# A change to a kernel

A Trainium2 kernel in raw Bass. Each change is traced through the code before it is run; then its result is given, and at the end why.

## The inputs

From the reference program:

~~~python
kernel_name = 'mk_gps_d1_gnn_r8_0a5db4'
~~~

The reference program's inputs, by name, type and shape:

~~~text
x: float32 [1250, 1024]
src: int32 [40000]
dst: int32 [40000]
L0_gnn_W_self0: float32 [1024, 1024]
L0_gnn_W_neigh0: float32 [1024, 1024]
L0_gnn_b0: float32 [1024]
L0_gnn_W_self1: float32 [1024, 1024]
L0_gnn_W_neigh1: float32 [1024, 1024]
L0_gnn_b1: float32 [1024]
L0_mix_Wq: float32 [1024, 1024]
L0_mix_Wk: float32 [1024, 1024]
L0_mix_Wv: float32 [1024, 1024]
L0_mix_proj: float32 [1024, 256]
L0_ffn_Wq: float32 [4, 1024, 1024]
L0_ffn_bq: float32 [4, 1024]
L0_ffn_Wk: float32 [4, 1024, 1024]
L0_ffn_bk: float32 [4, 1024]
L0_ffn_Wv: float32 [4, 1024, 1024]
L0_ffn_bv: float32 [4, 1024]
L0_ffn_Wg1: float32 [1024, 128]
L0_ffn_bg1: float32 [128]
L0_ffn_Wg2: float32 [128, 4]
L0_ffn_bg2: float32 [4]
L0_ffn_Wo: float32 [1024, 1024]
L0_ffn_bo: float32 [1024]
~~~

## The kernel

This version passes the check below. Parts that the changes do not touch are left out, as marked.

~~~python
import concourse.bass as bass
from concourse import mybir
from contextlib import ExitStack
class Count:
    def __init__(self):
        self.n, self.turn, self.per = 0, None, 0
    def add(self):
        self.n += 1
        return self.n if self.turn is None else self.turn * self.per + self.n
    def enter(self, turn, per):
        self.turn, self.per, self.start = turn, per, self.n
    def leave(self, turns):
        assert self.n - self.start == self.per, (self.n - self.start, self.per)
# ... lines 14 to 20 stand in the diff
    u32 = mybir.dt.uint32
    ALU, ACT, AX = mybir.AluOpType, mybir.ActivationFunctionType, mybir.AxisListType
    ds = bass.ds
    R, D = x.shape
    T = 125
    NT = R // T
    KB = D // 128
# ... lines 28 to 33 left out
    PB = PF_ // 128
    DW = 32
    NW = -(-R // DW)
    AW = NW * DW
    KW = NT * DW
    NE = fWq.shape[0]
    H, HD = 16, 64
    WQ = 256
    NQ = D // WQ
    CH = [(0, 418), (418, 416), (834, 416)]
    CM = CH[0][1]
# ... lines 45 to 55 left out
    SCH = [(0, 512), (512, 512), (1024, R - 1024)]
    SCALE = 0.125
    FAST_MAX = 4096.0
    assert R == NT * T and E == ET * T and ET == NG * GE and NW % 2 == 0
    ctx = ExitStack()
    with ctx:
        def sb(name, shape, dt=f32):
            return ctx.enter_context(nc.sbuf_tensor(name, shape, dt))
        def sem(name):
            return ctx.enter_context(nc.semaphore(name))
        ident = sb("ident", [128, 128])
# ... lines 67 to 73 stand in the diff
        st6 = sb("st6", [T, 2, 6])
        mv = sb("mv", [T, 8])
        stat = sb("stat", [T, NT, 2])
        zcol = sb("zcol", [T, 2])
        qkvb = sb("qkvb", [128, 3 * KB])
        pooled = sb("pooled", [128, NT, KB])
        pool8 = sb("pool8", [128, KB])
        gate = sb("gate", [1, 64])
        gidx = sb("gidx", [1, 8], u32)
        gidxf = sb("gidxf", [1, 8])
        hid = sb("hid", [128, 1])
        wsel = sb("wsel", [128, 2])
# ... lines 86 to 92 stand in the diff
        def at(name, shape, dt, offset):
            return nc.alloc_sbuf_tensor_at(name, shape, dt, offset=base_at + offset)
        XTh = at("XTh", [128, KB, R], f32r, 0)
        XTl = at("XTl", [128, KB, R], f32r, 40000)
        o = 80000
        Wst = at("Wst", [128, 2, KB // 2, WQ], f32, o)
        o += 8192
        Wh = [at(f"Wh{i}", [128, KB, WQ], f32r, o + 8192 * i) for i in range(2)]
        Wl = [at(f"Wl{i}", [128, KB, WQ], f32r, o + 16384 + 8192 * i) for i in range(2)]
        o += 32768
        G0 = o
# ... lines 104 to 106 left out
        iotw = at("iotw", [128, NW], f32, 18016)
        pcol = at("pcol", [128, 2], f32, 18176)
        gmm = at("gmm", [NG, 2], f32, 18208)
        cond = at("cond", [NG, 3, NW], f32, 18240)
        bnd = at("bnd", [NW, 2], f32, 18720)
        brow = at("brow", [1, 4, NW], f32, 18752)
        K0 = G0 + 77088
        slo = at("slo", [T, ET], f32, K0)
        key = at("key", [T, ET], f32, K0 + 1280)
        iot = at("iot", [128, KW], f16, K0 + 2560)
        tk = at("tk", [128, NW], f32, K0 + 3200)
        zw = at("zw", [T, 128], bf16, K0 + 3360)
        bint = at("bint", [1, 2, NW], i32, K0 + 3616)
# ... lines 120 to 126 stand in the diff
        Mkl = at("Mkl", [128, KB, PF_], f32r, G0 + 24576)
        L = G0 + 32768
        prh = at("prh", [128, KB, PF_], f32r, L)
        prl = at("prl", [128, KB, PF_], f32r, L + 8192)
        prf = at("prf", [128, KB, PF_], f32, L + 16384)
        xs = at("xs", [T, 2, D], f32, L + 24576)
        xn = at("xn", [T, 2, D], f32, L + 32768)
        xnh = [at(f"xnh{i}", [T, D], f32r, L + 4096 * i) for i in range(2)]
        xnl = [at(f"xnl{i}", [T, D], f32r, L + 8192 + 4096 * i) for i in range(2)]
        kph = at("kph", [T, 2, PF_], f32r, L + 16384)
        kpl = at("kpl", [T, 2, PF_], f32r, L + 18432)
        qph = at("qph", [128, PB, R], f32r, L)
        qpl = at("qpl", [128, PB, R], f32r, L + 10016)
# ... lines 140 to 143 left out
        kvh = at("kvh", [128, PB, D], f32r, G0 + 16384)
        kvl = at("kvl", [128, PB, D], f32r, G0 + 24576)
        xr = at("xr", [T, 2, D], f32, G0)
        bt2 = at("bt2", [T, 2, 512], f32, G0 + 8192)
        b1B = at("b1B", [T, D], f32, G0 + 12288)
# ... lines 149 to 170 stand in the diff
        KH = [at(f"KH{i}", [128, R], f32r, QK0[i]) for i in range(HB)]
        QS = [at(f"QS{i}", [128, R], f32r, QK0[i] + 5024) for i in range(HB)]
        KM = [at(f"KM{i}", [HD + 2, R], f32r, QK0[i] + 10048) for i in range(HB)]
        QM = [at(f"QM{i}", [HD + 2, R], f32r, QK0[i] + 15072) for i in range(HB)]
# ... lines 175 to 182 left out
        x2r = at("x2r", [T, 4, WQ], f32, V0)
        ot = at("ot", [T, 4, WQ], f32, V0 + 4096)
        boB = at("boB", [T, D], f32, V0 + 8192)
        ps = ctx.enter_context(nc.psum_tensor("ps", [128, 8 * 512], f32))
        def bank(i, p=128, n=512, c=0):
            return ps[0:p, 512 * i + c:512 * i + c + n]
        names = ["Mq", "Mk", "GT", "QP", "KV", "NUM", "Y0", "S0", "HT", "Y1", "S1", "X2", "Q", "K", "V", "O"]
        tiles = [KB, KB, 4, PB * 3, 4 * PB, 2 * NT, 4 * NT, 3 * KB, 3 * KB, 4 * NT, 4 * NT, 2 * NT, 3 * KB, 3 * KB,
                 4 * NT, 4 * NT]
        split = {"Mq", "Mk", "GT", "KV", "Y0", "Y1", "Q", "K", "V"}
        N, HI, STORED = {}, {}, {}
        n = h = 0
        st = 16
        for name, m in zip(names, tiles):
            N[name], HI[name], STORED[name] = n, h, st
            n += m
# ... lines 199 to 205 stand in the diff
        SIZE = dict(zip(names, tiles))
        def slot_free(ph, u, i):
            k = ORDER.index(ph)
            before = 0 if k == 0 else N[ORDER[k - 1]] + SIZE[ORDER[k - 1]] * (3 + u) // 4
# ... lines 210 to 213 left out
        WIN_Y0 = list(range(2, 2 * NT, 3))
        NS0 = NW // 2 - len(WIN_Y0)
        WIN_S0 = [list(range(j * NS0 // 12, (j + 1) * NS0 // 12)) for j in range(12)]
        assert len(WIN_Y0) % 2 == 0 and NS0 % 2 == 0
        WRDY = {k: 4 * i for i, k in enumerate(["Mq", "Mk", "Y0", "S0", "Y1", "S1", "Q", "K", "V", "O"])}
# ... lines 219 to 233 left out
        s_done = sem("s_done")
        s_st = [sem(f"s_st{k}") for k in range(4)]
        s_dve = sem("s_dve")
# ... lines 237 to 240 left out
        s_bnd = sem("s_bnd")
        s_oh = sem("s_oh")
        s_ohfree = sem("s_ohfree")
        s_win = sem("s_win")
# ... lines 245 to 250 stand in the diff
        s_x = [sem(f"s_x{k}") for k in range(2)]
        s_xn = sem("s_xn")
        s_xg = sem("s_xg")
        s_xh = sem("s_xh")
# ... lines 255 to 270 left out
        s_bt = [sem(f"s_bt{k}") for k in range(2)]
        s_b1 = sem("s_b1")
        s_y0 = [sem(f"s_y0{k}") for k in range(2)]
        s_s0 = [sem(f"s_s0{k}") for k in range(2)]
# ... lines 275 to 282 stand in the diff
        s_x2n = sem("s_x2n")
        s_pool = sem("s_pool")
        s_gmm = sem("s_gmm")
        s_ghid = sem("s_ghid")
# ... lines 287 to 312 left out
        def _(sp):
            for k in range(4):
                sp.sem_inc(s_st[k], 16)
# ... lines 316 to 326 left out
            for t in range(NT + 1):
                if t < NT:
                    if t >= 2:
                        sp.wait_ge(s_done, 4 + N["NUM"] + 2 * (t - 1))
                    sp.dma_start(xr[:, t % 2, :], xt[t, :, :]).then_inc(s_xr[t % 2], 16)
                if t >= 1:
                    for c in range(2):
                        sp.wait_ge(s_done, 4 + N["NUM"] + 2 * (t - 1) + c + 1)
                        sp.dma_start(base[(t - 1) * T:t * T, 512 * c:512 * c + 512], bt2[:, c, :])\
                          .then_inc(s_bt[c], 16)
            def store_cols(ph, outs, tb, per_quarter_blocks=2):
                with sp.Fori(0, 2) as i:
                    for j in range(12):
                        u, b, c = j // 6, j // 3 % 2, j % 3
                        c0, cn = CH[c]
                        slot = (N[ph] + j) % 4
                        sp.wait_ge(s_done, i * 12 + (4 + N[ph] + j + 1))
                        for o_, t_ in zip(outs, tb):
                            dst_ = o_[ds(i * 512 + (2 * u + b) * 128, 128), c0:c0 + cn]
                            sp.dma_start(dst_, t_[:, slot, 0:cn]).then_inc(s_st[slot], 16)
            def store_rows(ph, outs, tb):
                with sp.Fori(0, 2) as i:
                    for j in range(2 * NT):
                        u, t = j // NT, j % NT
                        slot = (N[ph] + j) % 4
                        sp.wait_ge(s_done, i * (2 * NT) + (4 + N[ph] + j + 1))
                        for o_, t_ in zip(outs, tb):
                            sp.dma_start(o_[t * T:(t + 1) * T, ds(i * 512 + u * WQ, WQ)], t_[0:T, slot, 0:WQ])\
                              .then_inc(s_st[slot], 16)
            def stored(ph_next):
                for k in range(4):
                    sp.wait_ge(s_st[k], STORED[ph_next])
            store_rows("Y0", [y0hi, y0lo], y0t)
            store_cols("S0", [s0T], [s0t])
            sp.wait_ge(s_winev, 2 + NW)
            sp.dma_start(adj.rearrange("(b p) d -> p b d", p=T), adjr[:, :, :].bitcast(f32)).then_inc(s_adj, 16)
            stored("HT")
            y0v = [a.rearrange("(s p) c -> p s c", p=T) for a in (y0hi, y0lo)]
            for blk in range(KB):
# ... lines 366 to 370 left out
                for c, (c0, cn) in enumerate(CH):
                    m = 3 * blk + c
                    if m >= 2:
                        sp.wait_ge(s_zt, m - 1)
                    elif m == 0:
# ... lines 376 to 395 stand in the diff
                    if t >= 2:
                        sp.wait_ge(s_acc, N["X2"] + 2 * (t - 1))
                    sp.dma_start(adt[t % 2][:, :, :].bitcast(f32), adv[:, :, t * T:(t + 1) * T])\
                      .then_inc(s_at[t % 2], 16)
                    if t >= 2:
                        sp.wait_ge(s_done, 4 + N["X2"] + 2 * (t - 1))
                    sp.dma_start(b2[:, t % 2, :], base[t * T:(t + 1) * T, :]).then_inc(s_b2[t % 2], 16)
                if t >= 1:
                    sp.wait_ge(s_done, 4 + N["X2"] + 2 * t)
                    sp.dma_start(x2d[(t - 1) * T:t * T, :], x2s[:, (t - 1) % 2, :]).then_inc(s_x2[(t - 1) % 2], 16)
                if t == 0:
                    sp.dma_start(wg1[:, :, :], Wg1.rearrange("(k p) n -> p k n", p=128)).then_inc(s_gw, 16)
                    sp.dma_start(wg2[:, :], Wg2).then_inc(s_gw, 16)
                    sp.dma_start(bgr[:, 0:NE], bg2.rearrange("(a n) -> a n", a=1)).then_inc(s_gw, 16)
                    with nc.allow_non_contiguous_dma(reason="one small column layout"):
                        sp.dma_start(bg1c[:, :], bg1.rearrange("(p a) -> p a", a=1)).then_inc(s_gw, 16)
            sp.wait_ge(s_acc, N["Q"])
            for k_, b_ in enumerate((fbq, fbk, fbv)):
                sp.dma_start(b3[:, k_, :], b_).then_inc(s_eb, 16)
            store_cols("Q", [qhi, qlo], ot2)
            store_cols("K", [khi, klo], ot2)
            store_rows("V", [vhi, vlo], ot2)
            stored("V")
            def load_qk(h):
                k, rows = h % HB, slice(h * HD, (h + 1) * HD)
                for d_, a_ in ((KH[k][0:HD], khi), (KH[k][HD:128], khi), (QS[k][0:HD], qhi), (QS[k][HD:128], qlo),
                               (KM[k][0:HD], klo), (QM[k][0:HD], qhi)):
                    sp.dma_start(d_.bitcast(f32), a_[rows, :]).then_inc(s_qk[k], 16)
            def load_v(h):
                k, cols = h % 2, slice(h * HD, (h + 1) * HD)
                for d_, a_ in ((VS[k][:, :, 0:HD], vhi), (VL[k][:, :, :], vlo)):
# ... lines 427 to 442 left out
            sp.dma_start(boB[:, :], bo.partition_broadcast(T)).then_inc(s_bo, 16)
            store_rows("O", [out], [ot])
            for k in range(4):
                sp.wait_ge(s_st[k], ST_END)
            sp.wait_ge(s_x2[0], 16 * (NT // 2))
            sp.wait_ge(s_x2[1], 16 * (NT // 2))
        @block.gpsimd
        def _(g):
# ... lines 451 to 455 left out
            g.affine_select(out=ident[:, :], in_=ident[:, :], compare_op=ALU.not_equal, fill=1.0,
                            base=0, pattern=[[-1, 128]], channel_multiplier=1).then_inc(s_const, 1)
            imp = dict(allow_small_or_imprecise_dtypes=True)
            g.iota(iot[:, :], pattern=[[1, KW]], base=0, channel_multiplier=0, **imp).then_inc(s_const, 1)
            g.iota(tk[:, :], pattern=[[KW, NW]], base=0, channel_multiplier=0, **imp).then_inc(s_const, 1)
            g.iota(iotw[:, :], pattern=[[1, NW]], base=0, channel_multiplier=0, **imp).then_inc(s_const, 1)
            g.iota(iot4[:, :], pattern=[[1, NE]], base=0, channel_multiplier=0, **imp).then_inc(s_const, 1)
            g.iota(pcol[:, 0:1], pattern=[[0, 1]], base=NG, channel_multiplier=-1, **imp).then_inc(s_const, 1)
            g.iota(pcol[:, 1:2], pattern=[[0, 1]], base=1, channel_multiplier=1, **imp).then_inc(s_const, 1)
# ... lines 465 to 506 left out
            g.wait_ge(s_wready, 2 * WRDY["Y0"] + 2)
            for j in range(4):
                if j:
                    g.wait_ge(s_wt, 4 * j)
                g.dma_start(wst_rows, mWv[j * WQ:(j + 1) * WQ, :].rearrange("(e p) n -> p e n", p=128))\
                 .then_inc(s_wv, 16)
            g.wait_ge(s_wt, 16)
            quarters("Y0", W_neigh0, 8)
            quarters("S0", W_self0, 12)
            quarters("Y1", W_neigh1, 16)
            quarters("S1", W_self1, 20)
            g.wait_ge(s_gate, 1)
            e1 = g.value_load(gidx[0:1, 0:1], min_val=0, max_val=NE - 1)
            e2 = g.value_load(gidx[0:1, 1:2], min_val=0, max_val=NE - 1)
            def expert_load(q, kh):
                wv = (fWq, fWk, fWv)[q // 4].rearrange("e (k p) n -> p e k n", p=128)
                for a, e in enumerate((e1, e2)):
                    g.dma_start(wst2[:, kh, a, :, :], wv[:, ds(e, 1), 4 * kh:4 * kh + 4, q % 4 * WQ:(q % 4 + 1) * WQ]
# ... lines 525 to 530 stand in the diff
                    if kh == 0:
                        g.wait_ge(s_acc, slot_free("QKV"[q // 4], q % 2, q % 4 // 2))
                    gp[0] += 1
                    split_half(wst2[:, kh, 0, :, :], q % 2, kh, gp[0])
                    if q < 11:
                        g.wait_ge(s_wready, 2 * WRDY["Q"] + 2 + 2 * q + kh + 1)
                        expert_load(q + 1, kh)
            g.wait_ge(s_acc, N["O"])
            for k in range(4):
                g.wait_ge(s_st[k], STORED["O"])
# ... lines 541 to 547 left out
            def odd_lows(i, hh):
                for q in range(UN):
                    n = hh * UN + q
                    if q % 2:
                        cn = CH[q // NT][1]
# ... lines 553 to 563 left out
        def _(act):
            act.sem_inc(s_winev, 2)
            act.sem_inc(s_ex, 2)
            own = Count()
            def order(ins):
                ins.then_inc(s_act, 1)
                act.wait_ge(s_act, own.add())
            def highs(ph, loops, per, dst_of, bias_of=None, p=128, cols=None, slots=0, uses=0, after=None):
                with act.Fori(0, loops) as i:
                    for j in range(per):
                        slot = (N[ph] + j) % 4
                        n_ = cols(j)
                        wait_apart(act, s_acc, i * per + (N[ph] + j + 1))
                        if uses:
                            wait_apart(act, s_st[slot], i * (uses * per // 4) + (STORED[ph] + uses * (j // 4)))
                        b_ = bias_of(i, j) if bias_of else 0.0
                        act.activation(dst_of(i, j).bitcast(f32r) if uses else dst_of(i, j), bank(slot, p, n_),
                                       ACT.Identity if bias_of else ACT.Copy, bias=b_).then_inc(s_hi, 1)
                        if after:
                            after(i, j)
            def window_out(w, u):
                wait_apart(act, s_win, w + 1)
                act.copy(adjr[:, :, ds(w * DW, DW)].bitcast(f32),
                         bank(4 + u, T, KW).rearrange("p (b d) -> p b d", d=DW)).then_inc(s_winev, 1)
# ... lines 588 to 592 left out
            def feature_exp(m, p, n_):
                act.wait_ge(s_elm, m + 1)
                act.activation(elm[0:p, m % 2, 0:n_], elm[0:p, m % 2, 0:n_], ACT.Exp).then_inc(s_ele, 1)
# ... lines 596 to 634 left out
            for j in range(4):
# ... lines 636 to 641 left out
                for b in range(PB):
                    m = PB * j + b
                    act.wait_ge(s_acc, N["KV"] + m + 1)
                    act.copy(kvh[:, b, j * WQ:(j + 1) * WQ], bank((N["KV"] + m) % 4, 128, WQ)).then_inc(s_hi, 1)
            for k in range(2):
                act.wait_ge(s_bt[k], 16 * NT)
            def y0_windows(i, j):
                if j in WIN_Y0:
                    k = WIN_Y0.index(j)
                    window_out(act.snap(i * len(WIN_Y0) + k), k % 2)
            highs("Y0", 2, 2 * NT, lambda i, j: y0t[0][0:T, (N["Y0"] + j) % 4, 0:WQ], p=T, cols=lambda j: WQ, uses=32,
                  after=y0_windows)
            act.wait_ge(s_done, 4 + N["S0"])
            for k in range(4):
                act.wait_ge(s_st[k], STORED["S0"])
            with act.Fori(0, 2) as i:
                for j in range(12):
                    slot, cn = (N["S0"] + j) % 4, CH[j % 3][1]
                    wait_apart(act, s_acc, i * 12 + (N["S0"] + j + 1))
                    wait_apart(act, s_st[slot], i * 48 + (STORED["S0"] + 16 * (j // 4)))
                    act.copy(s0t[:, slot, 0:cn], bank(slot, 128, cn)).then_inc(s_done, 1)
                    for k in WIN_S0[j]:
                        window_out(act.snap(i * NS0 + (2 * len(WIN_Y0) + k)), k % 2)
            for m in range(3 * KB):
                c0, cn = CH[m % 3]
# ... lines 667 to 677 stand in the diff
                transposed_hi(slice(t * T, (t + 1) * T), lambda b: 2 * (NT + t) + b + 1)
            act.wait_ge(s_gmm, 1)
            act.wait_ge(s_gw, 16 * 4)
            act.activation(hid[:, :], bank(6, 128, 1), ACT.Relu, bias=bg1c[:, 0:1]).then_inc(s_ghid, 1)
            act.wait_ge(s_pool, 2)
            act.activation(gate[:, 33:34], gate[:, 32:33], ACT.Exp).then_inc(s_ghid, 1)
            for k in range(2):
                act.wait_ge(s_x2[k], 16 * (NT // 2))
            for a, ph in enumerate(("Q", "K")):
                highs(ph, 2, 12, lambda i, j: ot2[0][:, (N[ph] + j) % 4, 0:CH[j % 3][1]],
                      bias_of=lambda i, j: qkvb[:, ds(i * 4 + (KB * a + j // 3), 1)], cols=lambda j: CH[j % 3][1], uses=32)
            highs("V", 2, 2 * NT, lambda i, j: ot2[0][0:T, (N["V"] + j) % 4, 0:WQ], p=T, cols=lambda j: WQ, uses=32)
# ... lines 690 to 694 left out
            def output_hi(i, k):
                h, (c0, cn) = k // 3, CH[k % 3]
# ... lines 697 to 699 left out
                act.activation(XTh[rows, ds(blk, 1), c0:c0 + cn].rearrange("p a n -> p (a n)"), OB[k % 2][rows, 0:cn],
                               ACT.Identity, bias=qkvb[rows, ds(blk + 2 * KB, 1)]).then_inc(s_ao, 1)
            def heads(i, last):
                for n in range(HB * UN):
                    h, q = n // UN, n % UN
                    c, j = q // NT, q % NT
                    cn = CH[c][1]
# ... lines 707 to 729 left out
            with act.Fori(0, 2) as i:
                for j in range(2 * NT):
                    slot, u, t = (N["O"] + j) % 4, j // NT, j % NT
                    act.wait_ge(s_done, i * (2 * NT) + (N["O"] + j + 1))
                    act.dma_start(x2r[:, slot, :], x2d[t * T:(t + 1) * T, ds(i * 512 + u * WQ, WQ)])\
                       .then_inc(s_x2r[slot], 16)
        @block.vector
        def _(dve):
            v_ = nc.vector
            dve.sem_inc(s_done, 4)
            dve.sem_inc(s_el[0], 2)
            dve.sem_inc(s_ob, 2)
            own = Count()
            def order(ins):
                ins.then_inc(s_dve, 1)
                dve.wait_ge(s_dve, own.add())
# ... lines 746 to 752 left out
            v_.tensor_copy(sf, raw[:, 0, :]).then_inc(s_dve, 1); own.add()
            v_.tensor_copy(df, raw[:, 1, :]).then_inc(s_dve, 1); own.add()
# ... lines 755 to 759 left out
            v_.scalar_tensor_tensor(slf, bf_, -float(T), sf, ALU.mult, ALU.add).then_inc(s_idx, 1)
            order(v_.scalar_tensor_tensor(kf, bf_, float(DW), df, ALU.mult, ALU.add))
            v_.scalar_tensor_tensor(kf, hf, float(KW - DW), kf, ALU.mult, ALU.add).then_inc(s_idx, 1)
# ... lines 763 to 769 left out
            v_.tensor_copy(slo[:, :].rearrange("e (p g) -> e g p", g=GE),
                           bank(4, T, ET).rearrange("e (g p) -> e g p", g=GE)).then_inc(s_dve, 1); own.add()
            dve.wait_ge(s_idxT, 2)
            v_.tensor_copy(key[:, :].rearrange("e (p g) -> e g p", g=GE),
                           bank(5, T, ET).rearrange("e (g p) -> e g p", g=GE)).then_inc(s_dve, 1); own.add()
            dve.wait_ge(s_idxT, 3)
            v_.tensor_reduce(bnd[:, 0:1], bank(6, NW, NG), AX.X, ALU.max).then_inc(s_idx, 1)
            v_.tensor_reduce(bnd[:, 1:2], bank(6, NW, NG, NG), AX.X, ALU.max).then_inc(s_idx, 1)
# ... lines 778 to 783 left out
            v_.memset(degmax[:, :], 0.0).then_inc(s_bnd, 1)
# ... lines 785 to 787 left out
            def window_onehots(w):
                lo = dve.value_load(bint[0:1, 0, ds(w, 1)], min_val=0, max_val=NG - 1)
                cnt = dve.value_load(bint[0:1, 1, ds(w, 1)], min_val=1, max_val=NG)
                before = dve.snap(tot, min_val=0, max_val=NW * NG)
                dve.reg_mov(at_tile, lo * GE)
                tk_ = tk[0:T, ds(w, 1)]
                with dve.Fori(0, cnt) as k:
                    col = dve.snap(at_tile, min_val=0, max_val=ET - GE)
                    r = dve.snap(((before + k) & (RING // GE - 1)) * GE, min_val=0, max_val=RING - GE)
                    dve.wait_ge(s_ohfree, (before + k) + 1)
                    ohs_, ohk_ = ohs[:, ds(r, GE), :], ohk[:, ds(r, GE), :]
                    slo_, key_ = slo[:, ds(col, GE)], key[:, ds(col, GE)]
                    v_.tensor_tensor(ohs_, iot[0:T, 0:128].unsqueeze(1).to_broadcast([T, GE, 128]),
                                     slo_.unsqueeze(2).to_broadcast([T, GE, 128]), ALU.is_equal)
                    for m in range(GE):
                        ins = v_.tensor_scalar(ohk_[:, m, :], iot[0:T, :], tk_, key_[:, m:m + 1], ALU.add, ALU.is_equal)
                    ins.then_inc(s_oh, 1)
                    dve.reg_add(at_tile, at_tile, GE)
                dve.reg_add(tot, tot, cnt)
            def lows(ph, loops, per, hi_of, lo_of, bias_of=None, p=128, cols=None, before=None, own=None,
                     own_per=0):
                with dve.Fori(0, loops) as i:
                    if own:
                        own.enter(i, own_per)
                    for j in range(per):
                        if before:
                            before(i, j)
                        slot = (N[ph] + j) % 4
                        dve.wait_ge(s_hi, i * per + (HI[ph] + j + 1))
                        a = bank(slot, p, cols(j))
                        if bias_of:
                            ins = v_.scalar_tensor_tensor(lo_of(i, j), a, bias_of(i, j), hi_of(i, j), ALU.add, ALU.subtract)
                        else:
                            ins = v_.tensor_sub(lo_of(i, j), a, hi_of(i, j))
                        ins.then_inc(s_done, 1)
                if own:
                    own.leave(loops)
            def normalise(src_, dst_, done, keep=None):
                for c in range(2):
                    v_.bn_stats(st6[:, c, :], src_[:, 512 * c:512 * c + 512]).then_inc(s_dve, 1)
                    last = own.add()
                dve.wait_ge(s_dve, last)
# ... lines 830 to 841 left out
                if keep is not None:
                    v_.tensor_copy(stat[:, keep, 0:1], mv[:, 0:1]).then_inc(s_dve, 1); own.add()
                    v_.tensor_copy(stat[:, keep, 1:2], mv[:, 5:6]).then_inc(s_dve, 1); own.add()
                v_.tensor_scalar(dst_, src_, mv[:, 0:1], mv[:, 5:6], ALU.subtract, ALU.mult).then_inc(done, 1)
            def transposed_lo(t, m, sums=None):
                for b in range(2):
                    dve.wait_ge(s_Thi, m(b))
                    a = bank(4 + b, 128, 4 * T).rearrange("p (k n) -> p k n", n=T)
                    if sums is not None:
                        v_.tensor_reduce(pooled[:, sums, 4 * b:4 * b + 4], a, AX.X, ALU.add).then_inc(s_dve, 1)
# ... lines 852 to 854 left out
            def feature(m, a, p, n_, full, hi_, lo_):
                s = m % 2
                dve.wait_ge(*full)
                v_.tensor_scalar(elm[0:p, s, 0:n_], a, 0.0, None, ALU.min).then_inc(s_elm, 1)
# ... lines 859 to 862 left out
                v_.tensor_sub(lo_, elf[0:p, s, 0:n_], hi_.bitcast(f32)).then_inc(s_ell, 1)
# ... lines 864 to 872 left out
            for t in range(NT):
                if t + 1 < NT:
                    x_tile(t + 1)
                if t < 8:
                    for j in range(2 * t, 2 * t + 2):
                        mh, ml = ((Mqh, Mql), (Mkh, Mkl))[j // 8]
                        dve.wait_ge(s_hi, j + 1)
                        v_.tensor_sub(ml[:, j % 8, :], bank(j % 4, 128, PF_), mh[:, j % 8, :].bitcast(f32))\
                          .then_inc(s_done, 1)
# ... lines 882 to 894 left out
            for j in range(4):
                dve.wait_ge(s_hi, HI["GT"] + j + 1)
                v_.tensor_sub(flat(GTl[:, 2 * j:2 * j + 2, :]), bank(j), flat(GTh[:, 2 * j:2 * j + 2, :]).bitcast(f32))\
                  .then_inc(s_done, 1)
            for j in range(PB * 3):
# ... lines 900 to 903 left out
                dve.sem_inc(s_done, 1)
            for j in range(4):
# ... lines 906 to 909 left out
                for b in range(PB):
                    m = PB * j + b
                    dve.wait_ge(s_hi, HI["KV"] + m + 1)
                    v_.tensor_sub(kvl[:, b, j * WQ:(j + 1) * WQ], bank((N["KV"] + m) % 4, 128, WQ),
                                  kvh[:, b, j * WQ:(j + 1) * WQ].bitcast(f32)).then_inc(s_done, 1)
            dve.wait_ge(s_b1, 16)
            for t in range(NT):
# ... lines 917 to 919 left out
                order(v_.tensor_scalar(zcol[:, 0:1], bank(4 + t % 2, T, 1), 1e-8, None, ALU.add))
                order(v_.reciprocal(zcol[:, 1:2], zcol[:, 0:1]))
                for c in range(2):
# ... lines 923 to 926 left out
                    v_.scalar_tensor_tensor(bt2[:, c, :], bank(m % 4, T, 512), zcol[:, 1:2],
                                            xr[:, t % 2, 512 * c:512 * c + 512], ALU.mult, ALU.add).then_inc(s_done, 1)
            def y0_windows(i, j):
                if j + 2 in WIN_Y0:
                    window_onehots(dve.snap(i * len(WIN_Y0) + WIN_Y0.index(j + 2)))
# ... lines 932 to 953 stand in the diff
                order(v_.tensor_add(z, z, s0c[:, m % 2, 0:cn]))
# ... lines 955 to 969 stand in the diff
                    s = t % 2
                    dve.wait_ge(s_b2[s], 16 * (t // 2 + 1))
                    if t >= 2:
                        dve.wait_ge(s_x2[s], 16 * (t // 2))
                        dve.wait_ge(s_T, 2 * (NT + t - 1))
                    for c in range(2):
                        m = N["X2"] + 2 * t + c
                        dve.wait_ge(s_acc, m + 1)
                        v_.scalar_tensor_tensor(x2s[:, s, 512 * c:512 * c + 512], bank(m % 4, T, 512), deginv[:, t:t + 1],
                                                b2[:, s, 512 * c:512 * c + 512], ALU.mult, ALU.add).then_inc(s_done, 1)
                    dve.wait_ge(s_done, 4 + N["X2"] + 2 * t + 2)
                    normalise(x2s[:, s, :], x2n[:, s, :], s_x2n)
                if t >= 1:
                    transposed_lo(slice((t - 1) * T, t * T), lambda b: 2 * (NT + t - 1) + b + 1, sums=t - 1)
            dve.wait_ge(s_dve, own.n)
            order(v_.tensor_reduce(pool8[:, :], pooled[:, :, :].rearrange("p t k -> p k t"), AX.X, ALU.add))
            v_.tensor_scalar(pool8[:, :], pool8[:, :], 1.0 / R, None, ALU.mult).then_inc(s_pool, 1)
# ... lines 987 to 989 left out
            order(v_.tensor_add(gate[:, 0:NE], bank(7, 1, NE), bgr[:, 0:NE]))
# ... lines 991 to 995 left out
            order(v_.tensor_scalar(gate[:, 34:35], gate[:, 33:34], 1.0, None, ALU.add))
            order(v_.reciprocal(gate[:, 40:41], gate[:, 34:35]))
# ... lines 998 to 1007 left out
            def combine(q4, kh, q):
# ... lines 1009 to 1011 left out
                v_.scalar_tensor_tensor(sa, sb_, wsel[:, 1:2], sa, ALU.mult, ALU.add).then_inc(s_comb, 1)
# ... lines 1013 to 1023 left out
            for q in range(4):
                for t in range(NT):
# ... lines 1026 to 1028 left out
                    slot = (N["V"] + j) % 4
                    dve.wait_ge(s_hi, HI["V"] + j + 1)
                    v_.tensor_sub(ot2[1][0:T, slot, 0:WQ].bitcast(f32r), bank(slot, T, WQ), ot2[0][0:T, slot, 0:WQ])\
                      .then_inc(s_done, 1)
# ... lines 1033 to 1053 left out
            def output_lo(i, k):
# ... lines 1055 to 1058 left out
                v_.scalar_tensor_tensor(XTl[rows, ds(blk, 1), c0:c0 + cn].rearrange("p a n -> p (a n)"),
                                        OB[k % 2][rows, 0:cn], qkvb[rows, ds(blk + 2 * KB, 1)],
                                        XTh[rows, ds(blk, 1), c0:c0 + cn].rearrange("p a n -> p (a n)").bitcast(f32),
                                        ALU.add, ALU.subtract).then_inc(s_aol, 1)
# ... lines 1063 to 1090 left out
            with dve.Fori(0, 2) as i:
                own.enter(i, 2 * NT)
                for j in range(2 * NT):
                    slot, u, t = (N["O"] + j) % 4, j // NT, j % NT
                    dve.wait_ge(s_acc, i * (2 * NT) + (N["O"] + j + 1))
                    dve.wait_ge(s_x2r[slot], i * 80 + 16 * (j // 4 + 1))
                    dve.wait_ge(s_st[slot], i * 80 + (STORED["O"] + 16 * (j // 4)))
                    order(v_.tensor_add(ot[:, slot, :], bank(slot, T, WQ), x2r[:, slot, :]))
                    v_.tensor_add(ot[:, slot, :], ot[:, slot, :], boB[:, ds(i * 512 + u * WQ, WQ)]).then_inc(s_done, 1)
            own.leave(2)
        @block.tensor
        def _(pe):
# ... lines 1103 to 1112 left out
            def weights_stationary(ph, bh, bl, chunks, after=None):
                per = 4 * len(chunks)
                with pe.Fori(0, 2) as i:
                    for u in range(2):
                        wait_weights(i, ph, u)
                        for b in range(2):
                            for c, (c0, cn) in enumerate(chunks):
                                j = (2 * u + b) * len(chunks) + c
                                slot = (N[ph] + j) % 4
                                pe.wait_ge(s_done, i * per + (N[ph] + j + 1))
# ... lines 1123 to 1129 left out
            def weights_moving(ph, ah, al, rows, count, after=None):
                per = 2 * count
                with pe.Fori(0, 2) as i:
                    for u in range(2):
                        wait_weights(i, ph, u)
                        for t in range(count):
                            j = u * count + t
                            slot = (N[ph] + j) % 4
                            pe.wait_ge(s_done, i * per + (N[ph] + j + 1))
# ... lines 1139 to 1160 left out
            def window(w, u):
                cnt = pe.value_load(bint[0:1, 1, ds(w, 1)], min_val=1, max_val=NG)
                before = pe.snap(tot, min_val=0, max_val=NW * NG)
                pe.wait_ge(s_winev, w + 1)
# ... lines 1165 to 1183 left out
            for t in range(NT):
                if t < 8:
                    pe.wait_ge(s_wready, 2 * (t + 1) + 2)
                    for b in range(2):
                        j = 2 * t + b
                        pe.wait_ge(s_done, j + 1)
# ... lines 1190 to 1198 left out
            pe.wait_ge(s_done, 4 + N["GT"])
# ... lines 1200 to 1227 left out
            for j in range(PB * 3):
                n_ = N["QP"] + j
                c0, cn = CH[j % 3]
                pb = j // 3
                pe.wait_ge(s_done, n_ + 1)
# ... lines 1233 to 1240 left out
            for j in range(4):
# ... lines 1242 to 1251 left out
                for b in range(PB):
                    n_ = N["KV"] + PB * j + b
                    pe.wait_ge(s_done, n_ + 1)
                    for k in range(KB):
                        ins = three(bank(n_ % 4, 128, WQ), GTh[:, k, b * 128:(b + 1) * 128],
# ... lines 1257 to 1260 left out
            pe.wait_ge(s_done, 4 + N["NUM"])
            for t in range(NT):
                rows = slice(t * T, (t + 1) * T)
                if t >= 2:
                    pe.wait_ge(s_done, 4 + N["NUM"] + 2 * (t - 2) + 1)
# ... lines 1266 to 1269 left out
                for c in range(2):
                    n_ = N["NUM"] + 2 * t + c
                    pe.wait_ge(s_done, n_ + 1)
                    for b in range(PB):
                        ins = three(bank(n_ % 4, T, 512), qph[:, b, rows], qpl[:, b, rows],
# ... lines 1275 to 1277 left out
            def y0_windows(i, j):
                if j in WIN_Y0:
                    k = WIN_Y0.index(j)
                    window(pe.snap(i * len(WIN_Y0) + k), k % 2)
            weights_moving("Y0", XTh, XTl, T, NT, after=y0_windows)
            def s0_windows(i, j):
# ... lines 1284 to 1294 stand in the diff
                for s_i in range(n_s):
                    yh, yl, ad = ys[s_i]
                    for part, y_ in enumerate((yh, yl)):
                        y_, ad_ = (y_, ad) if exact_first else (y_.bitcast(f32), ad.bitcast(f32))
# ... lines 1299 to 1301 left out
            def aggregate_cols(fast):
                for blk in range(KB):
                    for c, (c0, cn) in enumerate(CH):
# ... lines 1305 to 1307 left out
                        pe.wait_ge(s_done, N["HT"] + m + 1)
                        ins = counts_product(bank((N["HT"] + m) % 4, 128, cn),
                                             [(y0sh[blk % 2][:, s, :], y0sl[blk % 2][:, s, :], adjr[:, s, c0:c0 + cn])
# ... lines 1311 to 1313 left out
                aggregate_cols(True)
            with pe.Else():
                aggregate_cols(False)
# ... lines 1317 to 1324 stand in the diff
                        pe.wait_ge(s_at[t % 2], 16 * (t // 2 + 1))
                        for c in range(2):
                            n_ = N["X2"] + 2 * t + c
                            cols = slice(512 * c, 512 * c + 512)
                            pe.wait_ge(s_done, n_ + 1)
                            ins = counts_product(bank(n_ % 4, T, 512),
                                                 [(y1h[:, s, cols], y1l[:, s, cols], adt[t % 2][:, s, :])
                                                  for s in range(NT)], False, fast)
                            ins.then_inc(s_acc, 1)
                    if t:
# ... lines 1335 to 1337 left out
                        transposes(x2n[:, (t - 1) % 2, :], s_T)
# ... lines 1339 to 1344 left out
            for k in range(KB):
                ins = mm(bank(6, 128, 1), wg1[:, k, :], pool8[:, k:k + 1], start=k == 0, stop=k == KB - 1)
            ins.then_inc(s_gmm, 1)
            pe.wait_ge(s_ghid, 1)
            mm(bank(7, 1, NE), hid[:, :], wg2[:, :], start=True, stop=True).then_inc(s_gmm, 1)
            pe.wait_ge(s_pool, 3)
            mm(bank(6, NE, 128), gate[:, 52:56], ones[0:1, :], start=True, stop=True)
# ... lines 1352 to 1411 left out
            def heads(i, last):
                for n in range(HB * UN + LAG):
                    h, q = n // UN, n % UN
                    ahead = not (last and h == HB - 1) and n < HB * UN
# ... lines 1416 to 1419 left out
                    if n >= LAG:
                        values(i, n - LAG, last)
                    if q in ROWS_AT and ahead:
                        maxima_row(i, (h + 1) * NT + ROWS_AT.index(q))
            pe.wait_ge(s_done, 4 + N["O"])
# ... lines 1425 to 1435 left out
_INS = ['x', 'src', 'dst', 'L0_gnn_W_self0', 'L0_gnn_W_neigh0', 'L0_gnn_b0', 'L0_gnn_W_self1', 'L0_gnn_W_neigh1',
        'L0_gnn_b1', 'L0_mix_Wq', 'L0_mix_Wk', 'L0_mix_Wv', 'L0_mix_proj', 'L0_ffn_Wq', 'L0_ffn_bq', 'L0_ffn_Wk',
        'L0_ffn_bk', 'L0_ffn_Wv', 'L0_ffn_bv', 'L0_ffn_Wg1', 'L0_ffn_bg1', 'L0_ffn_Wg2', 'L0_ffn_bg2', 'L0_ffn_Wo',
# ... lines 1439 to 1445 stand in the diff
    import numpy as _np
    import concourse.bacc as _bacc
    from concourse import mybir as _mybir
    from concourse.bass_utils import run_bass_kernel_spmd as _run
# ... lines 1450 to 1464 left out
~~~

## The check

Each version is built for the chip and then run in the instruction-level simulator with its race detector on. The run must end, and the outputs must be finite and agree with the reference within bounds. A version can fail by a data race, a semaphore race, a deadlock, NaN or inf, wrong values, a read of memory that it has not written, or a refusal by the build. The simulator fills memory that was never written with NaN and refuses most reads of bytes that still belong to an earlier tile.

## Change 1, to the kernel above

~~~diff
--- before.py
+++ after.py
@@ -14,7 +14,7 @@
         self.turn, self.n = None, self.start + self.per * turns
 def gps_layer_kernel(nc, x, src, dst, W_self0, W_neigh0, b0, W_self1, W_neigh1, b1,
                      mWq, mWk, mWv, proj, fWq, fbq, fWk, fbk, fWv, fbv, Wg1, bg1, Wg2, bg2,
-                     Wo, bo, out, adj, base, y0hi, y0lo, s0T, y1hi, y1lo, x2d, qhi, qlo, khi, klo, vhi, vlo,
+                     Wo, bo, out, adj, base, y0hi, y0lo, s0T, x2d, qhi, qlo, khi, klo, vhi, vlo,
                      degrow):
     f32, f32r = mybir.dt.float32, mybir.dt.float32r
     bf16, f16, i32 = mybir.dt.bfloat16, mybir.dt.float16, mybir.dt.int32
@@ -67,7 +67,6 @@
         ones = sb("ones", [128, 128])
         onesr = sb("onesr", [128, 2], f32r)
         b0c = sb("b0c", [128, KB])
-        deginvB = sb("deginvB", [128, R])
         deginv = sb("deginv", [T, NT])
         degmax = sb("degmax", [1, 2])
         slow = sb("slow", [1, 1], i32)
@@ -86,7 +85,7 @@
         w4 = sb("w4", [NE, 128])
         iot4 = sb("iot4", [1, NE])
         att_m = sb("att_m", [T, 2])
-        ARENA = 203136
+        ARENA = 208160
         base_at = nc.sbuf_base
         base_at += -base_at % 32
         arena = sb("arena", [128, ARENA // 4])
@@ -120,7 +119,7 @@
         adjr = at("adjr", [T, NT, AW], f32r, G0)
         ohs = at("ohs", [T, RING, 128], bf16, G0 + 61984)
         ohk = at("ohk", [T, RING, KW], bf16, G0 + 61984 + 256 * RING)
-        degp = at("degp", [T, R], f32, G0 + 71744)
+        degp = at("degp", [T, R], f32, 203136)
         Mqh = at("Mqh", [128, KB, PF_], f32r, G0)
         Mql = at("Mql", [128, KB, PF_], f32r, G0 + 8192)
         Mkh = at("Mkh", [128, KB, PF_], f32r, G0 + 16384)
@@ -149,22 +148,23 @@
         y0t = [at(f"y0t{c}", [T, 4, WQ], f32, G0 + 51200 + 4096 * c) for c in range(2)]
         s0t = at("s0t", [128, 4, CM], f32, G0 + 51200)
         ot2 = [at(f"ot2{c}", [128, 4, CM], f32, G0 + 16384 + 6720 * c) for c in range(2)]
-        bs = at("bs", [T, 4, WQ], f32, G0 + 30720)
         y0sh = [at(f"y0sh{i}", [T, NT, 128], f32r, G0 + 51200 + 10240 * i) for i in range(2)]
         y0sl = [at(f"y0sl{i}", [T, NT, 128], f32r, G0 + 56320 + 10240 * i) for i in range(2)]
         s0c = at("s0c", [128, 2, CM], f32, G0 + 71744)
         zt = at("zt", [128, 2, CM], f32, G0 + 75104)
-        y1l = at("y1l", [T, NT, D], f32r, 80000)
-        adt = [at(f"adt{i}", [T, NT, T], f32r, G0 + 5024 * i) for i in range(2)]
-        b2 = at("b2", [T, 2, D], f32, G0 + 10048)
-        x2s = at("x2s", [T, 2, D], f32, G0 + 18240)
-        x2n = at("x2n", [T, 2, D], f32, G0 + 26432)
+        deginvB = at("deginvB", [128, R], f32, 203136)
+        y1l = at("y1l", [T, NT, D], f32r, G0)
+        bs = at("bs", [T, 4, WQ], f32, 203136)
+        adt = [at(f"adt{i}", [T, NT, T], f32r, 80000 + 5024 * i) for i in range(2)]
+        b2 = at("b2", [T, 2, D], f32, 80000 + 10048)
+        x2s = at("x2s", [T, 2, D], f32, 80000 + 18240)
+        x2n = at("x2n", [T, 2, D], f32, 80000 + 26432)
         V0 = G0 + 40960
         y1h = at("y1h", [T, NT, D], f32r, V0)
-        wg1 = at("wg1", [128, KB, 128], f32, G0 + 34816)
-        wg2 = at("wg2", [128, NE], f32, G0 + 38912)
-        bgr = at("bgr", [1, 8], f32, G0 + 38944)
-        bg1c = at("bg1c", [128, 1], f32, G0 + 38976)
+        wg1 = at("wg1", [128, KB, 128], f32, 80000 + 34624)
+        wg2 = at("wg2", [128, NE], f32, 80000 + 38720)
+        bgr = at("bgr", [1, 8], f32, 80000 + 38752)
+        bg1c = at("bg1c", [128, 1], f32, 80000 + 38784)
         wst2 = at("wst2", [128, 2, 2, KB // 2, WQ], f32, G0)
         b3 = at("b3", [NE, 3, D], f32, V0)
         QK0 = [80000, 80000 + 20096, G0, G0 + 20096]
@@ -199,7 +199,7 @@
             h += m if name in split else 0
             if name in ("S0", "S1", "O"):
                 st += 16 * (m // 4)
-            if name in ("Y0", "Y1", "Q", "K", "V"):
+            if name in ("Y0", "Q", "K", "V"):
                 st += 32 * (m // 4)
         END, ST_END = n, st
         ORDER = ["Mq", "Mk", "KV", "Y0", "S0", "Y1", "S1", "Q", "K", "V", "O"]
@@ -245,6 +245,7 @@
         s_winev = sem("s_winev")
         s_degp = sem("s_degp")
         s_deg = sem("s_deg")
+        s_slow = sem("s_slow")
         s_dinv = sem("s_dinv")
         s_adj = sem("s_adj")
         s_row = sem("s_row")
@@ -275,8 +276,6 @@
         s_zt = sem("s_zt")
         s_hh = sem("s_hh")
         s_bs = [sem(f"s_bs{k}") for k in range(4)]
-        s_y1h = sem("s_y1h")
-        s_y1l = sem("s_y1l")
         s_at = [sem(f"s_at{k}") for k in range(2)]
         s_b2 = [sem(f"s_b2{k}") for k in range(2)]
         s_x2 = [sem(f"s_x2{k}") for k in range(2)]
@@ -376,20 +375,15 @@
                         sp.wait_ge(s_deg, len(CH))
                     sp.dma_start(s0c[:, m % 2, 0:cn], s0T[blk * 128:(blk + 1) * 128, c0:c0 + cn])\
                       .then_inc(s_s0[m % 2], 16)
-            sp.wait_ge(s_dinv, 1)
+            sp.wait_ge(s_dinv, 3)
             sp.dma_start(degrow.rearrange("(a n) -> a n", a=1), deginvB[0:1, :]).then_inc(s_row, 16)
             sp.wait_ge(s_row, 16)
             with nc.allow_non_contiguous_dma(reason="one small column layout"):
                 sp.dma_start(deginv[:, :], degrow.rearrange("(t p) -> p t", p=T)).then_inc(s_row, 16)
-            store_rows("Y1", [y1hi, y1lo], ot2)
-            stored("S1")
-            y1v = [a.rearrange("(s p) c -> p s c", p=T) for a in (y1hi, y1lo)]
-            sp.dma_start(y1h[:, :, :].bitcast(f32), y1v[0]).then_inc(s_y1h, 16)
-            store_rows("S1", [base], [ot2[0]])
+            store_rows("S1", [base], [bs])
             stored("X2")
             sp.wait_ge(s_acc, N["X2"])
             sp.wait_ge(s_adj, 16)
-            sp.dma_start(y1l[:, :, :].bitcast(f32), y1v[1]).then_inc(s_y1l, 16)
             adv = adj.rearrange("(b p) d -> p b d", p=T)
             for t in range(NT + 1):
                 if t < NT:
@@ -525,6 +519,8 @@
                                 .rearrange("p e k n -> p (e k) n")).then_inc(s_we[kh], 16)
             for kh in range(2):
                 expert_load(0, kh)
+            for k in range(2):
+                g.wait_ge(s_x2[k], 16 * (NT // 2))
             for q in range(12):
                 for kh in range(2):
                     g.wait_ge(s_comb, 2 * q + kh + 1)
@@ -667,11 +663,11 @@
                 act.wait_ge(s_zt, m + 1)
                 act.copy(XTh[:, m // 3, c0:c0 + cn], zt[:, m % 2, 0:cn]).then_inc(s_hh, 1)
             act.wait_ge(s_adj, 16)
-            highs("Y1", 2, 2 * NT, lambda i, j: ot2[0][0:T, (N["Y1"] + j) % 4, 0:WQ], p=T, cols=lambda j: WQ, uses=32)
+            highs("Y1", 2, 2 * NT, lambda i, j: y1h[:, j % NT, ds(i * 512 + j // NT * WQ, WQ)], p=T, cols=lambda j: WQ)
             with act.Fori(0, 2) as i:
                 for j in range(2 * NT):
                     slot, u, t = (N["S1"] + j) % 4, j // NT, j % NT
-                    act.wait_ge(s_done, i * (2 * NT) + (N["S1"] + j + 1))
+                    act.wait_ge(s_st[slot], i * 80 + (STORED["S1"] + 16 * (j // 4)))
                     act.dma_start(bs[:, slot, :], base[t * T:(t + 1) * T, ds(i * 512 + u * WQ, WQ)])\
                        .then_inc(s_bs[slot], 16)
             for t in range(NT):
@@ -932,22 +928,35 @@
             lows("Y0", 2, 2 * NT, lambda i, j: y0t[0][0:T, (N["Y0"] + j) % 4, 0:WQ],
                  lambda i, j: y0t[1][0:T, (N["Y0"] + j) % 4, 0:WQ].bitcast(f32r), p=T, cols=lambda j: WQ,
                  before=y0_windows)
+            def column_sums(c0, n_):
+                v_.tensor_reduce(degp[:, ds(c0, n_)], adjr[:, :, ds(c0, n_)].bitcast(f32).rearrange("p b d -> p d b"),
+                                 AX.X, ALU.add).then_inc(s_degp, 1)
+            dve.wait_ge(s_winev, 2 + 2 * len(WIN_Y0) - 1)
+            column_sums(0, DW * (2 * len(WIN_Y0) - 1))
             with dve.Fori(0, 2) as i:
                 for k in range(NS0):
-                    window_onehots(dve.snap(i * NS0 + (2 * len(WIN_Y0) + k)))
+                    w = dve.snap(i * NS0 + (2 * len(WIN_Y0) + k))
+                    window_onehots(w)
+                    dve.wait_ge(s_winev, i * NS0 + (2 + 2 * len(WIN_Y0) + k))
+                    column_sums(dve.snap(i * (NS0 * DW) + (2 * len(WIN_Y0) + k - 1) * DW), DW)
             dve.wait_ge(s_winev, 2 + NW)
-            v_.tensor_reduce(degp[:, :], adjr[:, :, 0:R].bitcast(f32).rearrange("p b d -> p d b"), AX.X, ALU.add)\
-              .then_inc(s_degp, 1)
+            column_sums((NW - 1) * DW, R - (NW - 1) * DW)
             for c, (c0, cn) in enumerate(CH):
                 dve.wait_ge(s_deg, c + 1)
-                order(v_.tensor_scalar(deginvB[:, c0:c0 + cn], bank((6, 7, 4)[c], 128, cn), 1.0, None, ALU.max))
-            order(v_.reciprocal(deginvB[:, :], deginvB[:, :]))
-            order(v_.tensor_reduce(degmax[:, 0:1], deginvB[0:1, :], AX.X, ALU.min))
-            order(v_.tensor_scalar(degmax[:, 1:2], degmax[:, 0:1], 1.0 / FAST_MAX, None, ALU.is_lt))
-            v_.tensor_copy(slow[:, :], degmax[:, 1:2]).then_inc(s_dinv, 1)
+                v_.tensor_scalar(deginvB[:, c0:c0 + cn], bank((6, 7, 4)[c], 128, cn), 1.0, None, ALU.max)\
+                  .then_inc(s_dve, 1)
+                last = own.add()
+            dve.wait_ge(s_dve, last)
+            order(v_.tensor_reduce(degmax[:, 0:1], deginvB[0:1, :], AX.X, ALU.max))
+            order(v_.tensor_scalar(degmax[:, 1:2], degmax[:, 0:1], FAST_MAX, None, ALU.is_gt))
+            v_.tensor_copy(slow[:, :], degmax[:, 1:2]).then_inc(s_slow, 1)
+            for c0, cn in CH:
+                v_.reciprocal(deginvB[:, c0:c0 + cn], deginvB[:, c0:c0 + cn]).then_inc(s_dinv, 1)
             for m in range(3 * KB):
                 c0, cn = CH[m % 3]
                 z = zt[:, m % 2, 0:cn]
+                if m < 3:
+                    dve.wait_ge(s_dinv, m + 1)
                 dve.wait_ge(s_acc, N["HT"] + m + 1)
                 order(v_.tensor_mul(z, bank((N["HT"] + m) % 4, 128, cn), deginvB[:, c0:c0 + cn]))
                 dve.wait_ge(s_s0[m % 2], 16 * (m // 2 + 1))
@@ -955,15 +964,14 @@
                 v_.tensor_scalar(z, z, b0c[:, m // 3:m // 3 + 1], 0.0, ALU.add, ALU.max).then_inc(s_zt, 1)
                 dve.wait_ge(s_hh, m + 1)
                 v_.tensor_sub(XTl[:, m // 3, c0:c0 + cn], z, XTh[:, m // 3, c0:c0 + cn].bitcast(f32)).then_inc(s_done, 1)
-            lows("Y1", 2, 2 * NT, lambda i, j: ot2[0][0:T, (N["Y1"] + j) % 4, 0:WQ],
-                 lambda i, j: ot2[1][0:T, (N["Y1"] + j) % 4, 0:WQ].bitcast(f32r), p=T, cols=lambda j: WQ)
+            lows("Y1", 2, 2 * NT, lambda i, j: y1h[:, j % NT, ds(i * 512 + j // NT * WQ, WQ)].bitcast(f32),
+                 lambda i, j: y1l[:, j % NT, ds(i * 512 + j // NT * WQ, WQ)], p=T, cols=lambda j: WQ)
             with dve.Fori(0, 2) as i:
                 for j in range(2 * NT):
                     slot = (N["S1"] + j) % 4
                     dve.wait_ge(s_acc, i * (2 * NT) + (N["S1"] + j + 1))
                     dve.wait_ge(s_bs[slot], i * 80 + 16 * (j // 4 + 1))
-                    dve.wait_ge(s_st[slot], i * 80 + (STORED["S1"] + 16 * (j // 4)))
-                    v_.tensor_add(ot2[0][0:T, slot, 0:WQ], bank(slot, T, WQ), bs[:, slot, :]).then_inc(s_done, 1)
+                    v_.tensor_add(bs[:, slot, :], bank(slot, T, WQ), bs[:, slot, :]).then_inc(s_done, 1)
             dve.wait_ge(s_row, 32)
             for t in range(NT + 1):
                 if t < NT:
@@ -1284,11 +1292,11 @@
                 for k in WIN_S0[j]:
                     window(pe.snap(i * NS0 + (2 * len(WIN_Y0) + k)), k % 2)
             weights_stationary("S0", XTh, XTl, CH, after=s0_windows)
-            pe.wait_ge(s_degp, 1)
+            pe.wait_ge(s_degp, 2 + 2 * NS0)
             for c, (c0, cn) in enumerate(CH):
                 mm(bank((6, 7, 4)[c], 128, cn), ones[0:T, :], degp[:, c0:c0 + cn], start=True, stop=True)\
                     .then_inc(s_deg, 1)
-            pe.wait_ge(s_dinv, 1)
+            pe.wait_ge(s_slow, 1)
             slow_ = pe.value_load(slow[0:1, 0:1], min_val=0, max_val=1)
             def counts_product(dst_, ys, a, exact_first):
                 n_s = len(ys)
@@ -1317,8 +1325,7 @@
             pe.wait_ge(s_done, 4 + N["Y1"])
             weights_moving("Y1", XTh, XTl, T, NT)
             weights_moving("S1", XTh, XTl, T, NT)
-            pe.wait_ge(s_y1h, 16)
-            pe.wait_ge(s_y1l, 16)
+            pe.wait_ge(s_done, 4 + N["S1"])
             def aggregate_rows(fast):
                 for t in range(NT + 1):
                     if t < NT:
@@ -1439,7 +1446,7 @@
         'L0_ffn_bo']
 _OUTS = [((1250, 1024), 'float32')]
 _SCRATCH = [("adj", (1250, 1280)), ("base", (1250, 1024)), ("y0hi", (1250, 1024)), ("y0lo", (1250, 1024)),
-            ("s0T", (1024, 1250)), ("y1hi", (1250, 1024)), ("y1lo", (1250, 1024)), ("x2d", (1250, 1024)),
+            ("s0T", (1024, 1250)), ("x2d", (1250, 1024)),
             ("qhi", (1024, 1250)), ("qlo", (1024, 1250)), ("khi", (1024, 1250)), ("klo", (1024, 1250)), ("vhi", (1250, 1024)), ("vlo", (1250, 1024)),
             ("degrow", (1250,))]
 def kernel(**inputs):
~~~

### Trace

**Step 1. The diff, hunk by hunk.**
- Signature and `_SCRATCH`: `y1hi` and `y1lo` go.
- `deginvB` leaves its own allocation. `ARENA` goes from 203136 to 208160.
- `degp`, `deginvB` and `bs` all start at offset 203136.
- `y1l` moves to `G0`. `adt`, `b2`, `x2s`, `x2n` and the gate weights move to 80000 and up. `y1h` stays at `V0`.
- `STORED` gains nothing for Y1.
- `s_slow` is new; `s_y1h` and `s_y1l` go.
- sp: `s_dinv` wait becomes 3, the Y1 store and reloads go, and S1 stores from `bs`.
- gpsimd: waits on `s_x2` before the expert splits.
- act: Y1 highs go straight into `y1h`; the `bs` load waits on `s_st`.
- DVE: column sums per window, degree chain split, Y1 lows into `y1l`, S1 adds in place in `bs`.
- PE: `s_degp` 2+2*NS0, `s_slow`, and `s_done` 4+N["S1"] before X2.

**Step 2. Space.** With R=1250, T=125, NT=10 and KB=8, `G0` is 80000+8192+32768 = 120960. `degp` and `deginvB` need 5000 bytes: 203136+5000 = 208136, below 208160. `bs` needs 4096. The arena grows by 5024 and a 5000-byte tensor leaves, so net growth is at most 24 bytes. The growth is negligible.

**Step 3. Column sums.** NW=40, `WIN_Y0` = [2,5,8,11,14,17], so 12 windows fall in Y0 and NS0=14. `s_winev` starts at 2 and reaches w+3 after window w.
- First wait: 13, so windows 0..10 are out. The sum covers 32*11 = 352 columns. Correct.
- i=0, k=0: w=12, wait 14, windows 0..11 out, sum at 352. Correct.
- i=1, k=0: w=26, wait 28, windows 0..25 out, sum at 25*32. Correct.
- i=1, k=13: w=39, wait 41, sum at 38*32=1216. The tail waits for 42 and sums 1248..1249.

Increments are 1+28+1 = 30, equal to 2+2*14. Could DVE block PE? DVE publishes the one-hots of w before waiting for w-1, whose one-hots went out earlier. S0 copies are done by act. No cycle appears in the printed lines.

**Step 4. `degp` under `deginvB`.** Does DVE overwrite sums that PE still reads? DVE writes chunk c after `dve.wait_ge(s_deg, c + 1)`, when product c is complete. Products c+1 and above read disjoint columns. Closed by that wait.

**Step 5. Degree chain.** The three clamps are waited for by `dve.wait_ge(s_dve, last)`, and both small steps use `order`. The max is taken before the reciprocal, and `is_gt` 4096 on it matches the former test on the inverse. The reciprocals give `s_dinv` 1..3, and m<3 waits for m+1. For m=3 onward all three are already seen. PE takes `slow` after `s_slow`. sp waits for 3, so it reads the complete row.

**Step 6. Y1 kept in SBUF.** `y1h` occupies 161920..202880 and `y1l` 120960..161920. `adjr` reaches `G0+51200`, under both. Its DMA read is closed by `act.wait_ge(s_adj, 16)` before the highs, and its PE reads by `pe.wait_ge(s_done, 4 + N["Y1"])`. That wait also covers `zt`, `s0c` and `y0sh`. DVE lows follow `s_hi`. For i=0, j=0 the columns are 0..255; i=1, j=19 gives row tile 9, columns 768..1023. All 40 blocks are distinct. PE then waits for `4 + N["S1"]`, which includes all 40 lows and through them the highs. Each low has one PSUM input and one SBUF input, which is legal.

**Step 7. Tensors at 80000.** `adt` ends at 90048, `b2` at 98240, `x2s` at 106432, `x2n` at 114624, `wg1` at 118720, and `bg1c` starts at 118784, all below 120960. They overlie `Wst`, `Wh` and `Wl`. sp writes after `sp.wait_ge(s_acc, N["X2"])`, when the S1 products are over. Expert splits later rewrite `Wh`; the `x2s` stores are covered by the new `s_x2` waits (80 each), and the gate weights by `s_gate`. `wst2` over `y1l` is loaded after `s_gate`, which follows all of X2.

**Step 8. S1 counts.** `STORED` is 16 at Y0, 16+32*10 = 336 at S0, and 336+16*6 = 432 at HT. It stays 432 at Y1 and S1, and is 432+160 = 592 at X2. The act load for j=0..3, i=0 waits for 432; j=4..7 waits for 448, after that slot's S1 store. i=1 adds 80, matching five stores per slot. `s_bs` also grows by 80 per turn. The in-place add and slot reuse are sound.

**Step 9. `bs` under `deginvB`.** Who still reads `deginvB` when act loads `bs`? DVE's last read precedes the last HT `s_done`, so PE's Y1 start and act's Y1 highs follow it. The other reader is sp's DMA:
`sp.dma_start(degrow..., deginvB[0:1, :]).then_inc(s_row, 16)`.
It reads partition 0, bytes 203136..208136. The act DMAs for j=0..3 write partitions 0..124, together bytes 203136..207232, partition 0 included.

**Step 10. Is there an ordering for that pair?** The read's completion reaches `s_row` only. sp waits for 16, and DVE waits for 32 only after all of S1. act waits for `s_adj`, for `s_acc` of Y1, then for `s_st[slot]` 432. That value is complete with the S0 stores; sp itself required it at `stored("HT")`, before the `degrow` DMA was issued. Could Y1 products depend on sp indirectly? They need HT's `s_done`, bank drains, and weights split on gpsimd. The `s0c` loads feeding HT are issued before `degrow`, so they say nothing about it. The removed Y1 store used to be issued after `sp.wait_ge(s_row, 16)`, and the old `s_st` values for S1 needed it; with Y1 gone from `STORED`, that link is gone. Only j=4 onward waits on S1 stores, which follow `s_row`. The body of `wait_weights` is left out, but it serves weights. The DMA page of the Trainium skill says that nothing orders DMAs across the engines and that the completion semaphore is the available ordering. The pair remains unordered.

**Step 11. Remaining spots.** `base` is read for tile j before the in-place sum is stored there, through `s_bs` and `s_done`. `s_winev` is raised by act alone, in order. Banks 6, 7 and 4 are read by DVE before `s_slow` releases PE.

**Step 12. Weighing.** The arithmetic, counts and other overlays hold. One fault stands: the first four `bs` loads write over the `deginvB` row that sp's `degrow` DMA reads, with no semaphore path between them. In time the read usually ends long before Y1 finishes, so values would likely be right and a detector looking only at overlap in time could stay silent. A detector following semaphore order should report it. The forecast is a data race.

Verdict before the run: it fails with a data race (chance of passing: 30 in 100).

### Result

The version failed with a data race.

~~~text
RaceCondition: Single-core race (core 0)
WRITE(bs_114) without proper synchronization with prior op READ(deginvB_112) that updates s_row to 16, but this WRITE only waited on s_row >= 0. Both are SDMA packets (numbered per (queue, engine) ring, over the whole run, in the order their producers registered them): prior is packets on HWDGE queue of SP (qSPDynamicHW) engines 0 (#200 on engine 0); current is packets on HWDGE queue of Activation (qActDynamicHW) engines 0,1,2,3,4 (#0 on engine 0): different DMA queues, and nothing but a waited semaphore orders packets across queues. Remedy: wait the earlier DMA's semaphore before issuing the  [cut]
Prior Instruction I-652 :  SP DMACopy wait:S[s_dinv]>=3 out=[dt.float32@scratch_degrow_set:[[1250, 1], [1, 1250]]] in=[dt.float32@deginvB_112_set:[[1250, 1], [1, 1250]]] queue=qSPDynamicHW mode=Copy oob_is_err=True cce_op=AluOpType.bypass single_packet=False ant_dge_precooked=True  update:S[s_row]+=16
Current Instruction I-3915 : ACT DMACopy out=[dt.float32@bs_114_set+512:[[1024, 125], [1, 256]], R64[Activation_bcreg0_lo:Activation_bcreg0_hi]] in=[dt.float32@scratch_base_set:R[Activation_tmp_3913][[1024, 125], [1, 256]], R64[Activation_bcreg0_lo:Activation_bcreg0_hi]] queue=qActDynamicHW mode=Copy oob_is_err=True cce_op=AluOpType.bypass single_packet=False ant_dge_precooked=True  update:S[s_bs2]+=16
~~~

## Trying a fix

Step 10 already found it: I-652 is sp's `degrow` DMA, whose read of `deginvB` raises `s_row` to 16, and I-3915 is act's j=0 `bs` load, which updates `s_bs2` because slot 2 comes first. The load's proven `s_row` count is 0; the remedy text is cut.

~~~diff
--- before.py
+++ after.py
@@ -665,4 +665,5 @@
             act.wait_ge(s_adj, 16)
             highs("Y1", 2, 2 * NT, lambda i, j: y1h[:, j % NT, ds(i * 512 + j // NT * WQ, WQ)], p=T, cols=lambda j: WQ)
+            act.wait_ge(s_row, 32)
             with act.Fori(0, 2) as i:
                 for j in range(2 * NT):
~~~

The wait puts every `bs` load after both `s_row` DMAs, the `deginvB` read included; 32 is the final count, so no later increment can race with it. Both DMAs need only `s_dinv` and sp's earlier work, none of it after act's new wait, so no cycle appears. Space and other counts stay. The remaining risk is a fault in X2 or the expert loads that the first one hid; the printed orderings there hold, so a pass is likely. Chance of passing: 83 in 100.

The patched version passed the check.

The run confirms that with `act.wait_ge(s_row, 32)` in place no race or later fault shows; the patched version was not run on a chip. The patch cures the fault and keeps the change whole. A count of 16 would cover the `deginvB` read; 32 also orders the first `bs` loads after the `deginv` load, which shares no bytes with `bs`. Some of sp's lines before those two DMAs are left out; that none of them needs act past its new wait is borne out by the run, which ended without a deadlock. The same wait before the Y1 `highs` would serve, with more order.

## Why change 1 failed

The rule comes from the message and the Trainium skill's DMA page: across queues only a waited completion semaphore orders two DMAs. Before the change `bs` lay at `G0 + 30720` and `deginvB` had its own tensor, so the pair shared no bytes. A chip has the same hazard: a late read would put `base` values into `degrow`, hence `deginv` and X2, though the Y1 phase normally lies between the two, so a hit is unlikely; that is inferred, not measured.

The trace in hindsight. The forecast was right, by the real cause. Steps 9 and 10 decided it.

Step 7 is false in one number: "`adt` ends at 90048". The second buffer starts at 85024 and holds 10*125*4 = 5000 bytes, so it ends at 90024; 90048 is where `b2` starts, and the conclusion stands.

Step 10 left the body of `wait_weights` open; the message confirms that no path came through it. Step 12's remark that a detector "could stay silent" was an open doubt, now settled: the detector follows waited semaphores. The pass of the patched version, one added wait away, supports in simulation the counts and other overlays of steps 3 to 8.

To carry over. When a change places a new writer over a buffer that a DMA reads, find what orders that read's completion before the write; a wait on its completion semaphore that comes before the write serves, on the writer's own engine or on an engine whose later signal reaches the writer through waits. Within one ring a later packet's write follows an earlier packet's read without such a wait. Here, removing stores and their `STORED` share left the `s_st` threshold of the first four loads satisfied before the read was even issued.
